# A change to a kernel

A Trainium2 kernel in raw Bass. Each change is traced through the code before it is run; then its result is given, and at the end why.

## The inputs

The reference program's inputs, by name, type and shape:

~~~text
x: float32 [128, 64, 1024]
itok_B_8_3872: int32 [128]
L0_cond_log_dt: float32 [64]
L0_cond_C: float32 [64, 64, 2]
L0_cond_log_A_real: float32 [64, 64]
L0_cond_A_imag: float32 [64, 64]
L0_cond_D: float32 [64]
L0_ffn_route_w: float32 [8, 1024]
L0_ffn_A: float32 [8, 16, 1024]
L0_ffn_Bw: float32 [8, 1024, 16]
~~~

## The kernel

This version passes the check below. Parts that the changes do not touch are left out, as marked.

~~~python
import concourse.bass as bass
import numpy as np
from concourse import mybir
from contextlib import ExitStack
F32 = mybir.dt.float32
F32R = mybir.dt.float32r
I32 = mybir.dt.int32
ALU = mybir.AluOpType
ACT = mybir.ActivationFunctionType
AX = mybir.AxisListType
P = 128
ROUND = 12582912.0
TURN = 6.283185
def conv_ffn_kernel(nc, x, lens, log_dt, Cw, log_A_real, A_imag, D, route_w, Aw, Bw, out):
    B, H, L = x.shape
    N = A_imag.shape[1]
    E, R, _ = Aw.shape
    ER = E * R
    NB = L // P
    NE = NB // 2
    Q = 2 * P
    NS = NE - 1
    NW = ER + E
# ... lines 24 to 28 left out
    with ctx:
# ... lines 30 to 33 left out
        def sem(name):
            return ctx.enter_context(nc.semaphore(name))
        ident = sb("ident", [P, P])
# ... lines 37 to 39 left out
        quarter = sb("quarter", [P, 1])
# ... lines 41 to 48 left out
        A_rev = sb("A_rev", [P, NB, P])
        route_rev = sb("route_rev", [E, NB, P])
        B_nat = sb("B_nat", [P, NB, ER])
        Wt = sb("Wt", [P, NB, NW])
# ... lines 53 to 57 left out
        V, VH, VL, RHO = range(4)
        LR, M0, M1, BR, CK = range(5)
        pack1 = sb("pack1", [H, 4, 2, N])
        pack2 = sb("pack2", [H, 5, 2, N])
        tab1 = sb("tab1", [P, 4, H])
        tab2 = sb("tab2", [P, 5, H])
        FIRST = 4
        RHO_PARTS = [(0, 2 * FIRST), (2 * FIRST, H - 2 * FIRST)]
# ... lines 66 to 76 left out
        em1 = sb("em1", [H, N])
# ... lines 78 to 80 left out
        err = sb("err", [H, N])
        turns_of = sb("turns_of", [H, 2, N])
        Lm1 = sb("Lm1", [H, 2, N])
        Lre = sb("Lre", [H, N])
        prod = sb("prod", [H, 2, 2, N])
        cprod = sb("cprod", [H, 2, 2, N])
        Craw = sb("Craw", [H, 2, N])
        CA = sb("CA", [H, 2, N])
        warm = sb("warm", [P, 1])
        phase = sb("phase", [H, 2, N])
        rr = sb("rr", [H, 2 * N])
        er = sb("er", [H, 2 * N])
        sine = sb("sine", [H, 2, N])
        sine_half = sb("sine_half", [H, 2, N])
        cm1 = sb("cm1", [H, 2, N])
# ... lines 96 to 121 left out
        Shi = [sb(f"Shi{s}", [P, NS * P], F32R) for s in range(2)]
        Slo = [sb(f"Slo{s}", [P, NS * P], F32R) for s in range(2)]
        Y = sb("Y", [P, 2, NE, P])
# ... lines 125 to 132 left out
        psX = [bank("psXe"), bank("psXo")]
        psY = [bank("psYe"), bank("psYo")]
        psS = bank("psS")
        psZ = bank("psZ")
        psO = [bank("psO0"), bank("psO1")]
# ... lines 138 to 143 left out
        in_D = sem("in_D")
# ... lines 145 to 147 left out
        pad_done = sem("pad_done")
        consts = sem("consts")
        cols_set = sem("cols_set")
        zero_row = sem("zero_row")
# ... lines 152 to 157 stand in the diff
        den_set = sem("den_set")
        rden_set = sem("rden_set")
        ca_set = sem("ca_set")
        g_set = sem("g_set")
        tabs_turned = sem("tabs_turned")
        tab_done = sem("tab_done")
        rho_done = sem("rho_done")
        mag_done = sem("mag_done")
# ... lines 166 to 171 stand in the diff
        blo_set = sem("blo_set")
        x_in = [sem(f"x_in{s}") for s in range(4)]
        k_out = [sem(f"k_out{s}") for s in range(2)]
        t_in = [sem(f"t_in{s}") for s in range(2)]
# ... lines 176 to 190 left out
        b_mm = sem("b_mm")
# ... lines 192 to 208 left out
        y_mm = sem("y_mm")
        y_masked = sem("y_masked")
# ... lines 211 to 236 left out
        EDGES = list(range(0, H + 1, FIRST))
        parts = [Part(k, EDGES[k], EDGES[k + 1]) for k in range(len(EDGES) - 1)]
# ... lines 239 to 243 left out
        def is_head(h, *numbers):
            return h.n in numbers
        def exponents(eng, start, n):
            heads = slice(start, start + n)
            eng.tensor_tensor(rho16[:, heads, :],
                              tab1[:, RHO, heads].rearrange("p (h a) -> p h a", a=1).to_broadcast([P, n, G16]),
                              grid16[:, :].rearrange("p (a g) -> p a g", a=1).to_broadcast([P, n, G16]),
# ... lines 251 to 258 stand in the diff
        def run_steps(step):
            for i in range(1, H + 1):
                step(lambda d, i=i: Head(i + d))
        def col(t, h):
# ... lines 263 to 266 left out
        def _(sp):
# ... lines 268 to 288 left out
            def store_half(h, j):
                need(sp, added, h.n * 2 + j + 1)
                half = slice(j * 512, (j + 1) * 512)
                sp.dma_start(bass.AP(out.tensor, h.n * L + j * 512, [[H * L, P], [1, 512]]),
                             ost[h.s2][:, half]).then_inc(o_out[h.s2], 16)
# ... lines 294 to 324 left out
        def _(pool):
            pool.memset(zeros[:, :], 0.0).then_inc(zero_row, 1)
            pool.memset(Dcol[:, :], 0.0).then_inc(zero_row, 1)
            pool.memset(ident[:, :], 0.0).then_inc(consts, 1)
# ... lines 329 to 346 left out
            ar, Ai = exps[:, 0:N], A_im[:, :]
            C_parts = C_nat[:, :, :].rearrange("h n c -> h c n")
            def over(t):
                return t.rearrange("h (a n) -> h a n", a=1).to_broadcast([H, 2, N])
            pool.wait_ge(in_par, 32)
            pool.tensor_tensor(sq[:, 1, :], Ai, Ai, ALU.mult).then_inc(g_set, 1)
            pool.tensor_tensor(cprod[:, 1, :, :], C_parts, over(Ai), ALU.mult).then_inc(g_set, 1)
            pool.wait_ge(exps_set, 1)
            pool.tensor_tensor(sq[:, 0, :], ar, ar, ALU.mult).then_inc(g_set, 1)
            pool.wait_ge(g_set, 3)
            pool.tensor_tensor(den[:, :], sq[:, 0, :], sq[:, 1, :], ALU.add).then_inc(den_set, 1)
            pool.tensor_tensor(cprod[:, 0, :, :], C_parts, over(ar), ALU.mult).then_inc(g_set, 1)
# ... lines 359 to 364 stand in the diff
            pool.wait_ge(g_set, 6)
            pool.wait_ge(tab_done, 1)
            def angle_steps(part):
                need(pool, turns_done, part.k * 4)
                need(pool, frac2_done, part.k * 2)
                for t, table in ((step_h, VH), (step_t, V), (step_l, VL)):
                    pool.tensor_tensor(t[:, 0:part.n, :],
                                       tab1[:, table, part.heads].rearrange("p (h a) -> p h a", a=1)
                                       .to_broadcast([P, part.n, G16]),
                                       grid16[:, :].rearrange("p (a g) -> p a g", a=1)
                                       .to_broadcast([P, part.n, G16]), ALU.mult).then_inc(steps_done, 1)
            def turn_parts(part):
# ... lines 377 to 379 left out
                pool.tensor_tensor(frac1[:, :, 0:part.n, :], whole[:, :, 0:part.n, :],
                                   turns_h[:, :, 0:part.n, :], ALU.subtract).then_inc(frac1_done, 1)
            def weigh(part):
                need(pool, wave_done, part.k + 1)
                pool.wait_ge(mag_done, 4 if part.k > 1 else 2)
                for table, half, size in ((coarse, 0, COARSE), (fine, 0, FINE), (fine, 1, FINE)):
                    pool.tensor_tensor(table[:, half, part.heads, :], wave[:, size, 0:part.n, :],
                                       mag[:, size, part.heads, :], ALU.mult).then_inc(weighed, 1)
            def g_table(h):
                need(pool, mirrored, 4 * sum(part.start <= h.n for part in parts))
                need(pool, grev_done, h.n)
                wide = [P, 2, G16, G16]
                pool.tensor_tensor(
                    both[:, :, :, :],
                    coarse[:, :, h.n, :].rearrange("p t (a b) -> p t a b", b=1).to_broadcast(wide),
                    fine[:, :, h.n, :].rearrange("p t (a b) -> p t a b", a=1).to_broadcast(wide),
                    ALU.mult).then_inc(both_done, 1)
                need(pool, both_done, h.n + 1)
                need(pool, b_mm, h.n - 1)
                need(pool, ghi_done, h.n - 1)
                need(pool, glo_done, h.n - 1)
                pool.tensor_tensor(Grev[h.s2][:, :], both[:, 0, :, :].rearrange("p a b -> p (a b)"),
                                   both[:, 1, :, :].rearrange("p a b -> p (a b)"), ALU.add).then_inc(grev_done, 1)
            def g_lo(h):
                need(pool, ghi_done, h.n + 1)
                need(pool, y_mm, (h.n - 3) * 2)
                pool.tensor_tensor(Glo[h.s4][:, :], Grev[h.s2][:, :], Ghi[h.s4][:, :].bitcast(F32),
                                   ALU.subtract).then_inc(glo_done, 1)
            def x_lo(h):
                need(pool, xeven_done, h.n + 1)
                need(pool, y_mm, (h.n - 1) * 2)
                pool.tensor_tensor(Xlo[h.s2][:, 0, :], xeven[:, :], Xhi[h.s2][:, 0, :].bitcast(F32),
                                   ALU.subtract).then_inc(xlo_even, 1)
            def s_lo(h):
                need(pool, shi_done, h.n + 1)
                need(pool, y_mm, (h.n - 1) * 2)
                pool.tensor_tensor(Slo[h.s2][:, :], Sf[h.s2][:, :], Shi[h.s2][:, :].bitcast(F32),
                                   ALU.subtract).then_inc(slo_done, 1)
            def step(head):
# ... lines 419 to 422 left out
                if part_at(head(4)):
                    weigh(part_at(head(4)))
                if head(3).there and not is_head(head(0), 1):
                    g_table(head(3))
                if head(0).there:
# ... lines 428 to 459 stand in the diff
        def _(act):
# ... lines 461 to 467 stand in the diff
                need(act, whole_done, part.k)
                for size, scale in ((COARSE, float(G16)), (FINE, 1.0)):
                    act.activation(turns_h[:, size, 0:part.n, :], step_h[:, 0:part.n, :], ACT.Identity,
                                   scale=scale, bias=quarter[:, :]).then_inc(turns_done, 1)
                    act.activation(turns_t[:, size, 0:part.n, :], step_t[:, 0:part.n, :], ACT.Identity,
                                   scale=scale, bias=quarter[:, :]).then_inc(turns_done, 1)
            def sines(part):
                need(act, frac_done, part.k + 1)
                need(act, weighed, part.k * 3)
                act.activation(wave[:, :, 0:part.n, :], fraction[:, :, 0:part.n, :], ACT.Sin,
                               scale=TURN).then_inc(wave_done, 1)
            def magnitudes(heads):
                act.activation(mag[:, COARSE, heads, :], rho16[:, heads, :], ACT.Exp,
                               scale=float(G16)).then_inc(mag_done, 1)
                act.activation(mag[:, FINE, heads, :], rho16[:, heads, :], ACT.Exp).then_inc(mag_done, 1)
            def mirror(part):
                need(act, weighed, part.k * 3 + 3)
                top, low = slice(0, N), slice(N, P)
                for table, to, half, fr, scale in ((coarse, low, 1, top, 1.0), (coarse, top, 1, low, -1.0),
                                                   (fine, low, 0, top, 1.0), (fine, top, 1, low, 1.0)):
                    act.activation(table[to, half, part.heads, :], table[fr, half if table is fine else 0, part.heads, :],
                                   ACT.Copy, scale=scale).then_inc(mirrored, 1)
            def g_hi(h):
                need(act, grev_done, h.n + 1)
                need(act, y_mm, (h.n - 3) * 2)
                act.activation(Ghi[h.s4][:, :], Grev[h.s2][:, :], ACT.Copy).then_inc(ghi_done, 1)
            def m_matrix(h):
                need(act, b_mm, h.n - 1)
                for j, table in enumerate((M0, M1)):
# ... lines 497 to 508 stand in the diff
                need(act, kraw_done, h.n * 2 + 2)
                need(act, k_turned, h.n - 1)
                act.activation(kcol[h.s2][:, 0, :, 0:1], kraw[h.s2][:, :].rearrange("p (j a) -> p j a", a=1),
                               ACT.Copy).then_inc(khi_done, 1)
                need(act, khi_done, h.n + 1)
                for j in range(2):
                    act.activation(kcol[h.s2][:, 1, j, 0:1], kcol[h.s2][:, 0, j, 0:1].bitcast(F32), ACT.Identity,
                                   scale=-1.0, bias=kraw[h.s2][:, j:j + 1]).then_inc(klo_done, 1)
            def x_hi(h, j):
                need(act, xt_done, h.n * 2 + j + 1)
                need(act, y_mm, (h.n - 1) * 2)
                act.activation(eo(Xhi[h.s2], j), psX[j][:, :], ACT.Copy).then_inc(xhi_done, 1)
            def x_even(h):
                need(act, xlo_even, h.n)
                act.activation(xeven[:, :], psX[0][:, :], ACT.Copy).then_inc(xeven_done, 1)
# ... lines 524 to 527 left out
            def first_state(h):
# ... lines 529 to 531 left out
                act.activation(Sf[h.s2][:, 0:P], psS[:, 0:P], ACT.Copy).then_inc(s0_copied, 1)
            def s_hi(h):
                need(act, s_carried, h.n * 2 + 2)
                need(act, y_mm, (h.n - 1) * 2)
                act.activation(Shi[h.s2][:, :], Sf[h.s2][:, :], ACT.Copy).then_inc(shi_done, 1)
            def w_hi(h):
                need(act, wh_turned, h.n + 1)
                need(act, up_mm, (h.n - 1) * 2)
                act.activation(whi[h.s2][:, :], psWh, ACT.Copy).then_inc(whi_done, 1)
            def step(head):
                if head(-2).there:
                    store(head(-2))
                if head(0).there:
                    first_state(head(0))
                if head(3).there:
                    m_matrix(head(3))
                if head(1).there:
# ... lines 549 to 554 stand in the diff
                    s_hi(head(0))
                if head(1).there:
                    x_even(head(1))
                if head(3).there and not is_head(head(0), 1):
                    g_hi(head(3))
                if part_at(head(7)):
                    turns(part_at(head(7)))
                if part_at(head(4)):
# ... lines 563 to 569 stand in the diff
                    magnitudes(slice(2 * FIRST, H))
                if part_at(head(5)):
# ... lines 572 to 627 stand in the diff
            count = [0]
            def link(ins, but=0):
                count[0] += 1
                ins.then_inc(v_set, 1)
                dve.wait_ge(v_set, count[0] - but)
            TS, TT, STT = dve.tensor_scalar, dve.tensor_tensor, dve.scalar_tensor_tensor
            LOG2E, LN2_HI, LN2_LO = 1.4426950408889634, 0.693359375, -2.12194440e-4
            TAYLOR = (1 / 720, 1 / 120, 1 / 24, 1 / 6, 0.5, 1.0)
            def horner(p, r, c):
                return STT(p, p, c, r, ALU.add, ALU.mult)
            v, k, r, p, t = (ex[:, j, 0:N + 1] for j in range(5))
            dve.memset(quarter[0:N, :], -0.25).then_inc(cols_set, 1)
            dve.memset(quarter[N:P, :], 0.0).then_inc(cols_set, 1)
# ... lines 641 to 649 left out
            link(horner(p, r, TAYLOR[0]))
            link(horner(p, r, TAYLOR[1]), 1)
            link(TS(t.bitcast(I32), k, 127.0, None, ALU.add), 1)
            link(horner(p, r, TAYLOR[2]), 1)
            link(TS(t.bitcast(I32), t.bitcast(I32), 23, None, ALU.logical_shift_left), 1)
            for c in TAYLOR[3:]:
                link(horner(p, r, c))
            STT(exps[:, :], p, 1.0, t, ALU.add, ALU.mult).then_inc(exps_set, 1)
# ... lines 658 to 663 stand in the diff
            inv = 1.0 / (2.0 * np.pi)
# ... lines 665 to 675 stand in the diff
            link(TT(w2[:, :], w[:, :], w1, ALU.subtract), 1)
            link(TS(k, k, ROUND, None, ALU.subtract), 1)
            link(TS(err[:, :], w1, c1, None, ALU.mult), 1)
            link(STT(r, k, -LN2_HI, v, ALU.mult, ALU.add), 1)
# ... lines 680 to 685 stand in the diff
            link(STT(err[:, :], w2[:, :], -c1, err[:, :], ALU.mult, ALU.add), 1)
# ... lines 687 to 697 stand in the diff
            link(TS(turns_of[:, :, :], turns_of[:, :, :], ROUND, None, ALU.subtract), 1)
            link(horner(p, r, TAYLOR[5]), 1)
# ... lines 700 to 705 stand in the diff
            TS(phase[:, :, :], phase[:, :, :], 0.5, -0.5, ALU.min, ALU.max).then_inc(phases_done, 1)
            dve.wait_ge(v_set, count[0])
            link(STT(er[:, :], p, 1.0, t, ALU.add, ALU.mult), 1)
            e1, e256 = er[:, 0:N], er[:, N:2 * N]
            dve.wait_ge(den_set, 1)
            dve.reciprocal(rden[:, :], den[:, :]).then_inc(rden_set, 1)
            dve.wait_ge(rden_set, 1)
# ... lines 713 to 720 stand in the diff
                dve.tensor_scalar(whole[:, :, 0:part.n, :], turns_t[:, :, 0:part.n, :], ROUND, ROUND,
                                  ALU.add, ALU.subtract).then_inc(whole_done, 1)
            def fractions(part):
                need(dve, frac1_done, part.k + 1)
                need(dve, frac_done, part.k)
                for size, scale in ((COARSE, float(G16)), (FINE, 1.0)):
                    dve.scalar_tensor_tensor(frac2[:, size, 0:part.n, :], step_l[:, 0:part.n, :], scale,
                                             frac1[:, size, 0:part.n, :], ALU.mult, ALU.add).then_inc(frac2_done, 1)
# ... lines 729 to 733 left out
            def x_lo(h):
                need(dve, xhi_done, h.n * 2 + 2)
                need(dve, y_mm, (h.n - 1) * 2)
                dve.tensor_tensor(eo(Xlo[h.s2], 1), psX[1][:, :], eo(Xhi[h.s2], 1).bitcast(F32),
                                  ALU.subtract).then_inc(xlo_odd, 1)
            def largest(h):
                need(dve, z_mm, h.n + 1)
                need(dve, gate_done, h.n)
                dve.reduce_max(top[:, :], psZ[:, 0:E], axis=AX.X).then_inc(top_done, 1)
# ... lines 743 to 746 left out
            def first_best(h):
                need(dve, rank_done, h.n + 1)
                dve.reduce_max(best[:, :], rank, axis=AX.X).then_inc(best_done, 1)
# ... lines 750 to 773 left out
            def turn_k(h):
                need(dve, klo_done, h.n * 2 + 2)
                need(dve, k_out[h.s2], h.half * 32)
                dve.transpose(krow[h.s2][:, :, :, :].rearrange("p t j w -> p (t j w)"),
                              kcol[h.s2][:, :, :, :].rearrange("p t j w -> p (t j w)").bitcast(F32)).then_inc(k_turned, 1)
            def b_lo(h):
                need(dve, bhi_done, h.n + 1)
                need(dve, s_mm, h.n - 1)
                dve.tensor_tensor(Blo[h.s2][:, :, :], psB[:, :, 0:P], Bhi[h.s2][:, :, :].bitcast(F32),
                                  ALU.subtract).then_inc(blo_done, 1)
            def w_lo(h):
                need(dve, whi_done, h.n + 1)
                need(dve, up_mm, (h.n - 1) * 2)
                dve.tensor_tensor(wlo[h.s2][:, :], psWh, whi[h.s2][:, :].bitcast(F32),
                                  ALU.subtract).then_inc(wlo_done, 1)
            def cut(h, j):
                need(dve, y_mm, h.n * 2 + j + 1)
                need(dve, z_mm, h.n)
                dve.tensor_tensor(Y[:, j, :, :].rearrange("p a b -> p (a b)"), psY[j][:, :],
                                  mask[:, j, :, :].rearrange("p a b -> p (a b)"),
                                  ALU.mult).then_inc(y_masked, 1)
            def add(h, j):
# ... lines 796 to 798 left out
                half = slice(j * 512, (j + 1) * 512)
                dve.tensor_tensor(ost[h.s2][:, half], psO[j][:, :], xt[h.s4][:, half],
                                  ALU.add).then_inc(added, 1)
            def step(head):
# ... lines 803 to 820 left out
                if head(-1).there:
                    add(head(-1), 0)
                    add(head(-1), 1)
                if part_at(head(7)):
                    whole_turns(part_at(head(7)))
                if part_at(head(6)):
# ... lines 827 to 857 stand in the diff
                       ALU.is_gt).then_inc(mask_done, 1)
# ... lines 859 to 883 stand in the diff
            clamp(parts[1])
            run_steps(step)
        @block.tensor
        def _(pe):
            def three(dst, pairs, first, last):
                n = 3 * len(pairs)
                i = 0
                for (ah, al), (bh, bl) in pairs:
                    for a, b in ((ah, bh), (ah, bl), (al, bh)):
                        mm = pe.matmul(dst, a, b, start=first and i == 0, stop=last and i == n - 1,
                                       skip_group_check=True)
                        i += 1
                return mm
            def turn_x(h, j):
                need(pe, x_in[h.s4], h.quarter * 16 + 16)
                need(pe, *((xlo_odd, h.n) if j else (xeven_done, h.n)))
                for c in range(NE):
                    at = (2 * c + j) * P
                    last = pe.transpose(psX[j][:, c * P:(c + 1) * P], xt[h.s4][:, at:at + P], ident[:, :])
# ... lines 903 to 908 stand in the diff
                        last = pe.matmul(psZ[:, 0:NW], Y[:, j, c, :], Wt[:, 2 * c + j, :],
                                         start=(j == 0 and c == 0), stop=(j == 1 and c == NE - 1),
                                         skip_group_check=True)
                last.then_inc(z_mm, 1)
            def bring(h):
                need(pe, xhi_done, h.n * 2 + 2)
                need(pe, xlo_even, h.n + 1)
                need(pe, xlo_odd, h.n + 1)
                need(pe, bhi_done, h.n + 1)
# ... lines 918 to 924 stand in the diff
                       for j in range(2)], True, True).then_inc(s_mm, 1)
            def inputs(h):
                need(pe, added, (h.n - 3) * 2 - 1)
# ... lines 928 to 930 left out
                for j in range(2):
                    last = pe.matmul(psB[:, j, :], Grev[h.s2][:, j * P:(j + 1) * P],
                                     Mx[h.s2][:, :], start=True, stop=True, skip_group_check=True)
                last.then_inc(b_mm, 1)
            def within(h, j):
# ... lines 936 to 953 stand in the diff
                pe.transpose(psWh, wh[:, :], ident[:, :]).then_inc(wh_turned, 1)
            def up(h, ahead):
                need(pe, whi_done, h.n + 1)
                need(pe, wlo_done, h.n + 1)
                if ahead.there:
                    need(pe, blo_done, ahead.n + 1)
                for j in range(2):
                    need(pe, added, h.n * 2 - 1 + j)
                    half = slice(j * 512, (j + 1) * 512)
# ... lines 963 to 965 left out
            def step(head):
# ... lines 967 to 973 left out
                if head(-1).there:
                    project(head(-1))
                if head(0).there:
                    within(head(0), 0)
                    within(head(0), 1)
                if head(-1).there:
                    turn_wh(head(-1))
                if head(0).there:
# ... lines 982 to 1006 stand in the diff
                cols = slice((c % 4) * P, (c % 4 + 1) * P)
# ... lines 1008 to 1025 stand in the diff
def kernel(**inputs):
    import numpy as _np
    import concourse.bacc as _bacc
    from concourse import mybir as _mybir
# ... lines 1030 to 1041 left out
~~~

## The check

Each version is built for the chip and then run in the instruction-level simulator with its race detector on. The run must end, and the outputs must be finite and agree with the reference within bounds. A version can fail by a data race, a semaphore race, a deadlock, NaN or inf, wrong values, a read of memory that it has not written, or a refusal by the build. The simulator fills memory that was never written with NaN and refuses most reads of bytes that still belong to an earlier tile. The race detector takes semaphore waits and drains, with what follows from them, as order. Queue order serves between TensorE's matmuls and transposes, except in the row-tile case below; on another engine it does not order a compute instruction's write after an earlier compute instruction's read, whatever the distance. It also counts as data races, when nothing orders them, two engines on one PSUM bank and 32-partition quadrant, reads included; two matmuls from different row tiles of one tiling mode into one bank and quadrant; and two Pool instructions in which different Q7 cores both read or both write the same 16 partitions, the cores being counted from each operand's start partition. A wait on an engine's compute instruction covers its earlier compute instructions. Most reads of SBUF or PSUM bytes last written under another tensor's name are refused, padding included.

## Change 1, to the kernel above

~~~diff
--- before.py
+++ after.py
@@ -152,6 +152,9 @@
         v_set = sem("v_set")
         phases_done = sem("phases_done")
         sines_done = sem("sines_done")
+        rho_packed = sem("rho_packed")
+        rho_turned = sem("rho_turned")
+        rho_tab = sem("rho_tab")
         pack1_done = sem("pack1_done")
         pack2_done = sem("pack2_done")
         exps_set = sem("exps_set")
@@ -166,6 +169,7 @@
         mask_done = sem("mask_done")
         rev_done = sem("rev_done")
         w_turned = sem("w_turned")
+        route_turned = sem("route_turned")
         w_done = sem("w_done")
         b_turned = sem("b_turned")
         bhi_set = sem("bhi_set")
@@ -251,8 +255,7 @@
                               ALU.mult).then_inc(rho_done, 1)
         def weights():
             return [(Wt[:, 0:4, E:NW], psZ[:, :].rearrange("p (c w) -> p c w", w=P)),
-                    (Wt[:, 4:8, E:NW], psO[1][:, :].rearrange("p (c w) -> p c w", w=P)),
-                    (Wt[:, :, 0:E], psS[:, 0:NB * E].rearrange("p (c w) -> p c w", w=E))]
+                    (Wt[:, 4:8, E:NW], psO[1][:, :].rearrange("p (c w) -> p c w", w=P))]
         def need(eng, s, count):
             if count > 0:
                 eng.wait_ge(s, count)
@@ -359,6 +362,8 @@
             pool.wait_ge(g_set, 4)
             pool.tensor_tensor(Craw[:, 0, :], cprod[:, 0, 0, :], cprod[:, 1, 1, :], ALU.subtract).then_inc(g_set, 1)
             pool.tensor_tensor(Craw[:, 1, :], cprod[:, 0, 1, :], cprod[:, 1, 0, :], ALU.add).then_inc(g_set, 1)
+            pool.wait_ge(rho_tab, 1)
+            exponents(pool, *RHO_PARTS[0])
             pool.wait_ge(in_A, 16)
             pool.tensor_copy(A_rev[:, :, :],
                              A_nat[:, :].rearrange("p (c l) -> p c l", l=P)[:, :, ::-1]).then_inc(rev_done, 1)
@@ -428,32 +433,31 @@
                     s_lo(head(0))
                 if head(1).there:
                     x_lo(head(1))
-                if head(3).there and is_head(head(0), 1):
+                if is_head(head(0), 1):
+                    g_lo(head(1))
+                    weigh(parts[1])
                     g_table(head(3))
+                    g_lo(head(2))
                 if head(3).there:
                     g_lo(head(3))
             first = [Head(n) for n in range(4)]
-            exponents(pool, *RHO_PARTS[0])
             angle_steps(parts[0])
-            x_lo(first[0])
             turn_parts(parts[0])
             pool.wait_ge(rden_set, 2)
             pool.tensor_tensor(CA[:, :, :], Craw[:, :, :], over(rden[:, :]), ALU.mult).then_inc(ca_set, 1)
             pool.wait_ge(mag_done, 2)
             weigh(parts[0])
             g_table(first[0])
+            x_lo(first[0])
             g_table(first[1])
             g_lo(first[0])
             g_table(first[2])
             angle_steps(parts[1])
-            g_lo(first[1])
             s_lo(first[0])
             x_lo(first[1])
+            g_lo(first[1])
+            g_table(first[3])
             turn_parts(parts[1])
-            g_table(first[3])
-            g_lo(first[2])
-            weigh(parts[1])
-            g_lo(first[3])
             angle_steps(parts[2])
             run_steps(step)
         @block.scalar
@@ -461,7 +465,7 @@
             with nc.allow_non_contiguous_dma(reason="64 numbers"):
                 act.dma_start(logs[:, N:N + 1], log_dt.rearrange("(h a) -> h a", a=1)).then_inc(in_logs, 16)
             act.wait_ge(cols_set, 4)
-            act.activation(warm[:, :], quarter[:, :], ACT.Sin)
+            act.activation(warm[:, :], quarter[:, :], ACT.Exp)
             def turns(part):
                 need(act, steps_done, part.k * 3 + 3)
                 need(act, frac1_done, part.k)
@@ -497,12 +501,14 @@
                     act.activation(Mx[h.s2][:, j * N:(j + 1) * N], twin[:, j * N:(j + 1) * N], ACT.Copy,
                                    scale=col(tab2[:, table, :], h)).then_inc(mx_done, 1)
                 act.activation(Mx[h.s2][:, P:P + 1], col(tab2[:, CK, :], h), ACT.Copy).then_inc(mx_done, 1)
-            def b_hi(h):
+            def k_raw(h):
                 need(act, b_mm, h.n + 1)
                 need(act, klo_done, (h.n - 1) * 2)
                 act.activation(kraw[h.s2][:, 0:1], psB[:, 0, P:P + 1], ACT.Copy).then_inc(kraw_done, 1)
                 act.activation(kraw[h.s2][:, 1:2], psB[:, 1, P:P + 1], ACT.Identity,
                                bias=Dcol[:, h.n:h.n + 1]).then_inc(kraw_done, 1)
+            def b_hi(h):
+                need(act, b_mm, h.n + 1)
                 need(act, s_mm, h.n - 1)
                 act.activation(Bhi[h.s2][:, :, :], psB[:, :, 0:P], ACT.Copy).then_inc(bhi_done, 1)
             def k_split(h):
@@ -549,6 +555,7 @@
                     x_hi(head(1), 0)
                     x_hi(head(1), 1)
                 if head(2).there:
+                    k_raw(head(2))
                     b_hi(head(2))
                     k_split(head(2))
                 if head(0).there:
@@ -563,7 +570,10 @@
                     mirror(part_at(head(4)))
                 if head(-1).there:
                     w_hi(head(-1))
-                if head(3).there and is_head(head(0), 1):
+                if is_head(head(0), 1):
+                    g_hi(head(1))
+                    mirror(parts[1])
+                    g_hi(head(2))
                     g_hi(head(3))
                 if is_head(head(0), 2):
                     act.wait_ge(rho_done, 2)
@@ -572,56 +582,62 @@
                     sines(part_at(head(5)))
             first = [Head(n) for n in range(4)]
             x_hi(first[0], 0)
+            act.wait_ge(rho_turned, 1)
+            act.activation(tab1[:, RHO, :], psS[:, 0:H], ACT.Copy).then_inc(rho_tab, 1)
             x_hi(first[0], 1)
+            act.wait_ge(rho_done, 1)
+            magnitudes(slice(0, 2 * FIRST))
+            act.activation(warm[:, :], quarter[:, :], ACT.Sin)
+            act.wait_ge(tabs_turned, 1)
+            act.activation(tab1[:, 0:RHO, :], psY[0][:, 0:RHO * H].rearrange("p (t h) -> p t h", h=H),
+                           ACT.Copy).then_inc(tab_done, 1)
+            turns(parts[0])
+            act.wait_ge(phases_done, 1)
+            act.activation(sine[:, :, :], phase[:, :, :], ACT.Sin, scale=TURN).then_inc(sines_done, 1)
+            act.activation(sine_half[:, :, :], phase[:, :, :], ACT.Sin, scale=TURN / 2).then_inc(sines_done, 1)
+            sines(parts[0])
             x_even(first[0])
+            mirror(parts[0])
             act.wait_ge(in_rw, 16)
             act.activation(route_rev[:, :, :], route_nat[:, :].rearrange("p (c l) -> p c l", l=P)[:, :, ::-1],
                            ACT.Copy).then_inc(rev_done, 1)
-            act.wait_ge(tabs_turned, 1)
-            act.activation(tab1[:, :, :], psY[0][:, 0:4 * H].rearrange("p (t h) -> p t h", h=H),
-                           ACT.Copy).then_inc(tab_done, 1)
-            act.wait_ge(phases_done, 1)
-            act.activation(sine[:, :, :], phase[:, :, :], ACT.Sin, scale=TURN).then_inc(sines_done, 1)
-            act.activation(sine_half[:, :, :], phase[:, :, :], ACT.Sin, scale=TURN / 2).then_inc(sines_done, 1)
-            turns(parts[0])
-            act.wait_ge(rho_done, 1)
-            magnitudes(slice(0, 2 * FIRST))
-            sines(parts[0])
-            for dst, src in weights():
-                act.wait_ge(w_turned, 1)
-                act.activation(dst, src, ACT.Copy).then_inc(w_done, 1)
-            mirror(parts[0])
             act.wait_ge(tabs_turned, 2)
             act.activation(tab2[:, :, :], psX[0][:, 0:5 * H].rearrange("p (t h) -> p t h", h=H),
                            ACT.Copy).then_inc(tab_done, 1)
             act.wait_ge(tab_done, 2)
             m_matrix(first[0])
+            m_matrix(first[1])
+            act.wait_ge(in_D, 16)
+            k_raw(first[0])
+            k_split(first[0])
+            b_hi(first[0])
+            act.wait_ge(route_turned, 1)
+            act.activation(Wt[:, :, 0:E], psS[:, 0:NB * E].rearrange("p (c w) -> p c w", w=E),
+                           ACT.Copy).then_inc(w_done, 1)
             for j in range(2):
                 act.wait_ge(b_turned, j + 1)
                 act.activation(Bw_hi[:, j * 512:(j + 1) * 512], psY[j][:, :],
                                ACT.Copy).then_inc(bhi_set, 1)
-            act.wait_ge(in_D, 16)
-            b_hi(first[0])
-            k_split(first[0])
             g_hi(first[0])
-            m_matrix(first[1])
             first_state(first[0])
             x_hi(first[1], 0)
             x_hi(first[1], 1)
+            x_even(first[1])
+            k_raw(first[1])
             b_hi(first[1])
+            s_hi(first[0])
             k_split(first[1])
-            s_hi(first[0])
+            m_matrix(first[2])
             g_hi(first[1])
-            x_even(first[1])
-            turns(parts[1])
-            m_matrix(first[2])
+            for dst, src in weights():
+                act.wait_ge(w_turned, 1)
+                act.activation(dst, src, ACT.Copy).then_inc(w_done, 1)
+            k_raw(first[2])
             b_hi(first[2])
             k_split(first[2])
-            g_hi(first[2])
+            turns(parts[1])
+            m_matrix(first[3])
             sines(parts[1])
-            m_matrix(first[3])
-            g_hi(first[3])
-            mirror(parts[1])
             run_steps(step)
         @block.vector
         def _(dve):
@@ -658,6 +674,9 @@
             dve.wait_ge(exps_set, 1)
             dve.wait_ge(in_par, 32)
             ar, dt, Ai = exps[:, 0:N], exps[:, N:N + 1], A_im[:, :]
+            def over(t):
+                return t.rearrange("h (a n) -> h a n", a=1).to_broadcast([H, 2, N])
+            TS(pack1[:, RHO, :, :], over(ar), dt, -1.0, ALU.mult, ALU.mult).then_inc(rho_packed, 1)
             link(TS(rr[:, 0:N], ar, dt, -1.0, ALU.mult, ALU.mult), 1)
             link(TS(w[:, :], Ai, dt, None, ALU.mult))
             v, k, r, p, t = (ex[:, j, :] for j in range(5))
@@ -665,11 +684,11 @@
             c1 = float(np.round(inv * 2**14) / 2**14)
             c2 = float(np.round((inv - c1) * 2**27) / 2**27)
             c3 = float(inv - c1 - c2)
-            V0, VH0, VL0, rho = (pack1[:, j, 0, :] for j in (V, VH, VL, RHO))
+            V0, VH0, VL0 = (pack1[:, j, 0, :] for j in (V, VH, VL))
             w1, v1 = w12[:, :].bitcast(F32), v12[:, :].bitcast(F32)
             scales = (1.0, float(Q))
             link(TS(rr[:, N:2 * N], rr[:, 0:N], float(Q), None, ALU.mult), 1)
-            link(TS(V0, w[:, :], inv, None, ALU.mult), 1)
+            link(TS(pack1[:, V, :, :], over(w[:, :]), inv, None, ALU.mult), 1)
             link(TS(v, rr[:, :], 88.0, -87.0, ALU.min, ALU.max), 1)
             link(dve.tensor_copy(w12[:, :], w[:, :]), 1)
             link(TS(k, v, LOG2E, ROUND, ALU.mult, ALU.add), 1)
@@ -680,6 +699,7 @@
             link(dve.tensor_copy(v12[:, :], V0), 1)
             link(STT(r, k, -LN2_LO, r, ALU.mult, ALU.add), 1)
             link(TT(err[:, :], v1, err[:, :], ALU.subtract), 1)
+            link(dve.tensor_copy(pack1[:, VH, :, :], over(v1)), 1)
             link(TS(p, r, 1.0 / 5040, None, ALU.mult), 1)
             link(STT(err[:, :], w1, -c2, err[:, :], ALU.mult, ALU.add), 1)
             link(horner(p, r, TAYLOR[0]), 1)
@@ -687,11 +707,9 @@
             link(horner(p, r, TAYLOR[1]), 1)
             link(STT(err[:, :], w2[:, :], -c2, err[:, :], ALU.mult, ALU.add), 1)
             link(horner(p, r, TAYLOR[2]), 1)
-            link(STT(VL0, w1, -c3, err[:, :], ALU.mult, ALU.add), 1)
-            link(dve.tensor_copy(VH0, v1), 1)
-            link(dve.tensor_copy(rho, rr[:, 0:N]), 1)
-            link(horner(p, r, TAYLOR[3]))
-            dve.tensor_copy(pack1[:, :, 1, :], pack1[:, :, 0, :]).then_inc(pack1_done, 1)
+            dve.wait_ge(v_set, count[0])
+            STT(pack1[:, VL, :, :], over(w1), -c3, over(err[:, :]), ALU.mult, ALU.add).then_inc(pack1_done, 1)
+            link(horner(p, r, TAYLOR[3]), 1)
             for j, e in enumerate(scales):
                 link(TS(turns_of[:, j, :], V0, e, ROUND, ALU.mult, ALU.add), 1)
             link(horner(p, r, TAYLOR[4]), 1)
@@ -700,6 +718,7 @@
             for j, e in enumerate(scales):
                 link(STT(phase[:, j, :], VH0, e, turns_of[:, j, :], ALU.mult, ALU.subtract), 1)
             link(TS(t.bitcast(I32), k, 127.0, None, ALU.add), 1)
+            dve.wait_ge(pack1_done, 1)
             for j, e in enumerate(scales):
                 link(STT(phase[:, j, :], VL0, -e, phase[:, j, :], ALU.mult, ALU.add), 1)
             link(TS(t.bitcast(I32), t.bitcast(I32), 23, None, ALU.logical_shift_left), 1)
@@ -713,8 +732,6 @@
             TS(rden[:, :], rden[:, :], -2.0, None, ALU.mult).then_inc(rden_set, 1)
             dve.wait_ge(consts, 9)
             dve.wait_ge(tab_done, 1)
-            def over(t):
-                return t.rearrange("h (a n) -> h a n", a=1).to_broadcast([H, 2, N])
             def whole_turns(part):
                 need(dve, turns_done, part.k * 4 + 4)
                 need(dve, frac1_done, part.k)
@@ -827,31 +844,32 @@
                     fractions(part_at(head(6)))
                     clamp(part_at(head(6)))
             first = [Head(n) for n in range(4)]
+            whole_turns(parts[0])
             dve.wait_ge(v_set, count[0])
             dve.wait_ge(sines_done, 2)
             link(TT(Lm1[:, 1, :], e1, sine[:, 0, :], ALU.mult), 1)
             link(STT(cm1[:, :, :], sine_half[:, :, :], -2.0, sine_half[:, :, :], ALU.mult, ALU.mult), 1)
-            link(TT(pack2[:, BR, 0, :], sine[:, 1, :], e256, ALU.mult), 1)
+            fractions(parts[0])
+            dve.wait_ge(v_set, count[0])
             link(TT(em1[:, :], e1, cm1[:, 0, :], ALU.mult), 1)
-            whole_turns(parts[0])
-            link(STT(pack2[:, LR, 0, :], cm1[:, 1, :], 1.0, e256, ALU.add, ALU.mult), 1)
-            link(STT(Lm1[:, 0, :], e1, -1.0, em1[:, :], ALU.add, ALU.add), 1)
-            fractions(parts[0])
             clamp(parts[0])
+            dve.wait_ge(v_set, count[0])
+            link(STT(Lm1[:, 0, :], e1, -1.0, em1[:, :], ALU.add, ALU.add))
+            link(STT(pack2[:, LR, :, :], over(cm1[:, 1, :]), 1.0, over(e256), ALU.add, ALU.mult), 1)
             dve.wait_ge(ca_set, 1)
             link(TT(prod[:, 1, :, :], CA[:, :, :], over(Lm1[:, 1, :]), ALU.mult), 1)
+            link(TT(prod[:, 0, :, :], CA[:, :, :], over(Lm1[:, 0, :]), ALU.mult), 1)
             link(TS(Lre[:, :], Lm1[:, 0, :], 1.0, None, ALU.add), 1)
-            link(TT(prod[:, 0, :, :], CA[:, :, :], over(Lm1[:, 0, :]), ALU.mult))
             link(TT(pack2[:, CK, 0, :], prod[:, 0, 0, :], prod[:, 1, 1, :], ALU.subtract), 1)
-            link(TT(pack2[:, CK, 1, :], prod[:, 0, 1, :], prod[:, 1, 0, :], ALU.add))
-            link(dve.tensor_copy(pack2[:, LR, 1, :], pack2[:, LR, 0, :]), 1)
-            link(TS(pack2[:, BR, 1, :], pack2[:, BR, 0, :], -1.0, None, ALU.mult), 1)
-            link(TT(prod[:, 0, :, :], pack2[:, CK, :, :], over(Lre[:, :]), ALU.mult), 1)
-            link(TT(prod[:, 1, :, :], pack2[:, CK, :, :], over(Lm1[:, 1, :]), ALU.mult))
-            link(TT(pack2[:, M0, 0, :], prod[:, 0, 0, :], prod[:, 1, 1, :], ALU.subtract), 1)
-            link(TT(pack2[:, M1, 0, :], prod[:, 0, 1, :], prod[:, 1, 0, :], ALU.add))
-            dve.tensor_copy(pack2[:, M0, 1, :], pack2[:, M1, 0, :]).then_inc(pack2_done, 1)
-            TS(pack2[:, M1, 1, :], pack2[:, M0, 0, :], -1.0, None, ALU.mult).then_inc(pack2_done, 1)
+            link(TT(pack2[:, CK, 1, :], prod[:, 0, 1, :], prod[:, 1, 0, :], ALU.add), 1)
+            link(TT(pack2[:, BR, 0, :], sine[:, 1, :], e256, ALU.mult), 1)
+            link(STT(pack2[:, BR, 1, :], sine[:, 1, :], -1.0, e256, ALU.mult, ALU.mult), 1)
+            link(TT(cprod[:, 0, :, :], pack2[:, CK, :, :], over(Lre[:, :]), ALU.mult), 1)
+            link(TT(cprod[:, 1, :, :], pack2[:, CK, :, :], over(Lm1[:, 1, :]), ALU.mult))
+            for table, half, a, b, op in ((M0, 0, (0, 0), (1, 1), ALU.subtract), (M1, 0, (0, 1), (1, 0), ALU.add),
+                                          (M0, 1, (0, 1), (1, 0), ALU.add), (M1, 1, (1, 1), (0, 0), ALU.subtract)):
+                TT(pack2[:, table, half, :], cprod[:, a[0], a[1], :], cprod[:, b[0], b[1], :],
+                   op).then_inc(pack2_done, 1)
             def masks(start, stop):
                 for c in range(start, stop):
                     TS(mask[:, c % 2, c // 2, :], lens_f[:, :], posn[:, c:c + 1], None,
@@ -859,25 +877,24 @@
             x_lo(first[0])
             dve.wait_ge(in_len, 16)
             link(dve.tensor_copy(lens_f[:, :], lens_i[:, :]))
-            dve.wait_ge(tab_done, 1)
-            exponents(dve, *RHO_PARTS[1])
+            masks(0, 3)
+            turn_k(first[0])
+            b_lo(first[0])
+            dve.wait_ge(tab_done, 2)
             for j in range(2):
                 dve.wait_ge(bhi_set, j + 1)
                 TT(Bw_lo[:, j * 512:(j + 1) * 512], psY[j][:, :],
                    Bw_hi[:, j * 512:(j + 1) * 512].bitcast(F32), ALU.subtract).then_inc(blo_set, 1)
-            turn_k(first[0])
-            b_lo(first[0])
-            masks(0, 4)
-            dve.wait_ge(tab_done, 2)
             carry(first[0])
             x_lo(first[1])
+            b_lo(first[1])
             turn_k(first[1])
-            b_lo(first[1])
-            masks(4, NB)
+            exponents(dve, *RHO_PARTS[1])
+            masks(3, NB)
             whole_turns(parts[1])
             dve.wait_ge(mask_done, NB)
+            b_lo(first[2])
             turn_k(first[2])
-            b_lo(first[2])
             cut(first[0], 0)
             cut(first[0], 1)
             fractions(parts[1])
@@ -903,6 +920,8 @@
                 last.then_inc(xt_done, 1)
             def project(h):
                 need(pe, wlo_done, h.n)
+                if is_head(h, 0):
+                    pe.wait_ge(w_done, 3)
                 for j in range(2):
                     need(pe, y_masked, h.n * 2 + j + 1)
                     for c in range(NE):
@@ -918,7 +937,7 @@
                 need(pe, blo_done, h.n + 1)
                 need(pe, s_carried, h.n * 2)
                 if is_head(h, 0):
-                    pe.wait_ge(w_done, 3)
+                    pe.wait_ge(w_done, 1)
                 w = NS * P
                 three(psS[:, 0:w],
                       [((Bhi[h.s2][:, j, :], Blo[h.s2][:, j, :]), (Xhi[h.s2][:, j, 0:w], Xlo[h.s2][:, j, 0:w]))
@@ -936,18 +955,23 @@
                 need(pe, t_in[h.s2], h.half * 16 + 16)
                 K = [(T[h.s4][:, 0, j * P:(j + 1) * P], T[h.s4][:, 1, j * P:(j + 1) * P]) for j in (1, 0)]
                 X = [(Xhi[h.s2][:, j, :], Xlo[h.s2][:, j, :]) for j in range(2)]
+                need(pe, y_masked, h.n * 2 - 1 + j)
+                products = [(K[0], X[j])] + [(K[1], X[0])] * j
                 if is_head(h, 0):
-                    pe.wait_ge(blo_set, j + 1)
-                need(pe, y_masked, h.n * 2 - 1 + j)
-                three(psY[j][:, :], [(K[0], X[j])] + [(K[1], X[0])] * j, True, False)
+                    three(psY[j][:, :], products, False, True).then_inc(y_mm, 1)
+                else:
+                    three(psY[j][:, :], products, True, False)
             def from_states(h):
                 need(pe, shi_done, h.n + 1)
                 need(pe, slo_done, h.n + 1)
                 need(pe, glo_done, h.n + 1)
                 for j in range(2):
                     G = tuple(g[h.s4][:, (1 - j) * P:(2 - j) * P] for g in (Ghi, Glo))
-                    three(psY[j][:, P:512], [(G, (Shi[h.s2][:, :], Slo[h.s2][:, :]))],
-                          False, True).then_inc(y_mm, 1)
+                    S = (Shi[h.s2][:, :], Slo[h.s2][:, :])
+                    if is_head(h, 0):
+                        three(psY[j][:, P:512], [(G, S)], True, False)
+                    else:
+                        three(psY[j][:, P:512], [(G, S)], False, True).then_inc(y_mm, 1)
             def turn_wh(h):
                 need(pe, wh_done, h.n + 1)
                 need(pe, wlo_done, h.n)
@@ -982,25 +1006,29 @@
                     from_states(head(0))
                 if head(-1).there:
                     up(head(-1), head(2))
-            def turn_tables(pack, bank_, n):
-                for t in range(n):
-                    last = pe.transpose(bank_[:, t * H:(t + 1) * H],
+            def turn_tables(pack, tables, bank_):
+                for i, t in enumerate(tables):
+                    last = pe.transpose(bank_[:, i * H:(i + 1) * H],
                                         pack[:, t, :, :].rearrange("h a n -> h (a n)"), ident[0:H, 0:H])
-                last.then_inc(tabs_turned, 1)
+                return last
+            def keep_warm(bank_, n):
+                for _ in range(n):
+                    pe.matmul(bank_[:, 0:P], ident[:, :], ident[:, :], start=True, stop=True, skip_group_check=True)
             first = [Head(n) for n in range(3)]
             pe.wait_ge(consts, 9)
             turn_x(first[0], 0)
+            pe.wait_ge(rho_packed, 1)
+            turn_tables(pack1, [RHO], psS).then_inc(rho_turned, 1)
             turn_x(first[0], 1)
             pe.wait_ge(pack1_done, 1)
-            turn_tables(pack1, psY[0], 4)
-            pe.wait_ge(rev_done, 2)
+            turn_tables(pack1, [V, VH, VL], psY[0]).then_inc(tabs_turned, 1)
+            pe.wait_ge(rev_done, 1)
             for c in range(NB):
                 cols = slice((c % 4) * P, (c % 4 + 1) * P)
-                pe.transpose((psO[1] if c // 4 else psZ)[:, cols], A_rev[:, c, :], ident[:, :])
-            for c in range(NB):
-                last = pe.transpose(psS[:, c * E:(c + 1) * E], route_rev[:, c, :],
-                                    ident[0:E, 0:E])
+                last = pe.transpose((psO[1] if c // 4 else psZ)[:, cols], A_rev[:, c, :], ident[:, :])
             last.then_inc(w_turned, 1)
+            pe.wait_ge(rho_tab, 1)
+            keep_warm(psS, 2)
             pe.wait_ge(in_B, 16 * E)
             pe.wait_ge(tab_done, 1)
             for c in range(NB):
@@ -1008,18 +1036,28 @@
                 last = pe.transpose(psY[c // 4][:, cols], B_nat[:, c, :], ident[:, :])
                 if c % 4 == 3:
                     last.then_inc(b_turned, 1)
-            pe.wait_ge(pack2_done, 2)
+            pe.wait_ge(pack2_done, 4)
             pe.wait_ge(xeven_done, 1)
-            turn_tables(pack2, psX[0], 5)
+            turn_tables(pack2, [LR, M0, M1, BR, CK], psX[0]).then_inc(tabs_turned, 1)
+            pe.wait_ge(rev_done, 2)
+            for c in range(NB):
+                last = pe.transpose(psS[:, c * E:(c + 1) * E], route_rev[:, c, :],
+                                    ident[0:E, 0:E])
+            last.then_inc(route_turned, 1)
+            keep_warm(psO[0], 3)
             inputs(first[0])
+            pe.wait_ge(w_done, 1)
+            keep_warm(psS, 2)
             bring(first[0])
             turn_x(first[1], 0)
             turn_x(first[1], 1)
             inputs(first[1])
+            pe.wait_ge(blo_set, 2)
+            keep_warm(psY[0], 8)
+            from_states(first[0])
             within(first[0], 0)
             within(first[0], 1)
             inputs(first[2])
-            from_states(first[0])
             run_steps(step)
 _INS = ['x', 'itok_B_8_3872', 'L0_cond_log_dt', 'L0_cond_C', 'L0_cond_log_A_real', 'L0_cond_A_imag',
         'L0_cond_D', 'L0_ffn_route_w', 'L0_ffn_A', 'L0_ffn_Bw']
~~~

### Trace

**1. The diff, in order.**
- New semaphores: rho_packed, rho_turned, rho_tab, route_turned.
- weights() loses its route entry.
- Pool: exponents part 0 moves ahead of A_rev; x_lo, g_lo, g_table and weigh are reordered; step 1 gains g_lo(2), weigh(parts[1]), g_table(4), g_lo(3).
- Act: warm is written twice; b_hi is split into k_raw and b_hi; RHO is copied from psS; the rest is reordered; step 1 gains g_hi(2), mirror(parts[1]), g_hi(3).
- DVE: pack1 is written through over(); the pack2 algebra uses cprod; masks split 0..3 and 3..NB; exponents part 1 moves later.
- PE: project and bring wait on different w_done counts; head 0 runs from_states before within; turn_tables takes a list; keep_warm writes psS, psO[0], psY[0]; A and route transposes are separated.

**2. RHO path.** DVE writes `pack1[:, RHO, :, :]` as ar*dt*-1 in both halves, after exps_set and in_par. PE waits rho_packed 1 and transposes into psS[:, 0:H]. Act waits rho_turned 1, copies to tab1 RHO and increments rho_tab. Pool waits rho_tab 1, then reads tab1 and grid16. The writer of grid16 is left out. Any earlier Pool write is covered by `pool.wait_ge(g_set, 4)`, and earlier DVE writes are covered through rho_packed. No cycle forms, since consts and exps_set come before all of it.

**3. Can rho_done 1 be met by the wrong engine?** Pool increments first. DVE's exponents now follows turn_k(first[1]), which needs klo_done 4, issued by Act after `magnitudes(slice(0, 2 * FIRST))`. The DVE increment is therefore after Act's wait for 1.

**4. Can rev_done 1 be met by route_rev while A_rev is unfinished?** PE now waits for 1, and both Pool and Act increment. Act's route_rev stands after mirror(parts[0]), which needs weighed 3. Pool's weigh(parts[0]) is behind A_rev on its queue, and a wait on it covers A_rev. So value 1 is always Pool's and value 2 Act's. PE waits for 2 before reading route_rev.

**5. DVE pack1.** V is written through over(w) after w's full wait. v12 is copied from V0; STT r follows with link 1, so v12 is complete before err and VH read it. The VH copy finishes before STT err is issued. Before VL stands `dve.wait_ge(v_set, count[0])`, so w1 and err are complete. VL increments pack1_done and not v_set; its later reader in phase is behind `dve.wait_ge(pack1_done, 1)`. horner 3 reads p from horner 2, already waited. horner 4 comes two instructions after horner 3. The final turns_of subtraction follows horner 4, whose link leaves turns j=1 complete. All four tables have both halves.

**6. DVE pack2.** cm1 is waited before em1; em1 is waited before Lm1[0]; Lm1[0] has a full link. CK0 reads prod[0], finished once Lre's link has passed. cprod[0] reads CK[1] with BR0 and BR1 between. Is cprod still read by Pool? Craw's instructions precede the ca_set increment on Pool, and DVE waits ca_set 1. The last loop gives M0 = (c00-c11, c01+c10) and M1 = (c01+c10, c11-c00), matching the old copy and negation. pack2_done reaches 4 and PE waits for 4.

**7. Reversed accumulation for head 0.** PE waits blo_set 2, so Act and DVE have read both psY banks. keep_warm sets bits on psY[0] columns 0:128. from_states writes `psY[j][:, P:512]` with start=True; the Trainium skill's PSUM page says that clears the bits of the whole 2 KiB bank over the written quadrants. Columns 0:128 are left clear and 128:512 set. within then writes 0:512 with start=False: the first matmul overwrites 0:128 and adds on 128:512, later ones add everywhere. j=1 is the same without keep_warm. y_mm becomes 1 after within j=0 and 2 after j=1, so cut(0, j) sees a finished bank and the X, S and G buffers are free at 2. Head 1's within waits y_masked 1 and 2. The values agree.

**8. Other banks.** psS: RHO is read before keep_warm by rho_tab 1. Route transposes follow on PE, and Act reads them after route_turned. PE waits w_done 1 before keep_warm and bring. psZ and psO[1]: Act reads them up to w_done 3; project(0) waits for 3, and up(0) is behind it. psX[0]: PE waits xeven_done 1 before pack2; turn_x(1) is behind bhi_done 1, which follows Act's tab2 copy. psO[0]: keep_warm precedes its first use there. The placement of psB and lines 928-930 are left out; k_raw remains ahead of b_hi on Act, so a wait on bhi_done or blo_done still covers it.

**9. The second warm write.** Between the two writes Act waits rho_done 1. Pool issued that after rho_tab, an Act instruction later than the first write. They are ordered.

**10. Prologue progress.** Act turns(parts[0]) needs steps_done 3 from Pool. DVE whole_turns needs turns_done 4. Pool turn_parts follows, then DVE fractions and clamp, Act sines, Pool weigh, Act mirror, and g_table(0). Act k_raw(0) needs b_mm 1; PE reaches inputs(0) without w_done. Act then gives w_done 1 and PE enters bring(0). DVE supplies turn_k(0), b_lo(0), then carry(0); Act s_hi(0); Pool s_lo(0). The three waits of from_states are met: glo_done 1 comes from g_lo(0), after g_hi(0). within(0) needs T from turn_k(0), through SP lines left out.

**11. Middle part.** inputs(2) needs tables 2: g_table(2) needs b_mm 1, ghi_done 1, glo_done 1, and m_matrix(2) needs b_mm 1. k_raw(2) then gets b_mm 3, and turns(parts[1]) reaches turns_done 8. DVE whole_turns, b_lo(2), turn_k(2), cut(0), fractions and clamp give frac_done 2 for sines. Pool g_lo(1) has g_hi(1) before; g_table(3) needs ghi and glo 2, both met.

**12. Step 1 and later.** Before its new block, Act needs b_mm 4 for k_raw(3); inputs(3) has grev_done 4 from the prologue. from_states(1) needs glo_done 2, also met. Pool then runs g_lo(2), weigh(1), g_table(4), g_lo(3), g_lo(4); Act runs g_hi(2), mirror(1), g_hi(3), g_hi(4). g_table(4) asks mirrored 8, b_mm 3, ghi_done 3 and glo_done 3, all supplied. g_hi(4) asks y_mm 2. Step 2's from_states(2) needs glo_done 3. weighed reaches 6 before sines(parts[2]) in step 3. In the last steps the is_head(…, 1) branches are false.

**13. Weighing.** No fault remains in the printed lines. The riskiest new access is within(0) adding with start=False after from_states; the start=True matmul there, clearing the whole bank behind `pe.wait_ge(blo_set, 2)`, closes it. The next is rev_done 1, closed by mirror's wait on weighed 3. The remaining doubt lies in unseen waits. The forecast is that the version passes.

Verdict before the run: it passes the check (chance of passing: 83 in 100).

### Result

The version passed the check.

## Why change 1 passed

A near version failed with a data race:

~~~text
RaceCondition: Single-core race (core 0)
READ(cm1) without proper synchronization with prior op WRITE(cm1) which is DVE instruction #62, but this READ is only synchronized with DVE instructions through #61.
Prior Instruction I-4916 : DVE TensorScalarPtr wait:S[v_set]>=49 out=[dt.float32@cm1_set:[[128, 64], [1, 128]]] in=[dt.float32@sine_half_set:[[128, 64], [1, 128]], -2, dt.float32@sine_half_set:[[128, 64], [1, 128]]] op0=AluOpType.mult reverse0=False op1=AluOpType.mult reverse1=False apply_transpose=False is_tensor_scalar_addr=False is_scalar_tensor_tensor=True is_tensor_tensor_scan=False negate_second_output=False  update:S[v_set]++1
[cut]
~~~

From that version to this one:

~~~diff
--- before.py
+++ after.py
@@ -851,6 +851,8 @@
             link(STT(cm1[:, :, :], sine_half[:, :, :], -2.0, sine_half[:, :, :], ALU.mult, ALU.mult), 1)
             fractions(parts[0])
-            link(TT(em1[:, :], e1, cm1[:, 0, :], ALU.mult))
+            dve.wait_ge(v_set, count[0])
+            link(TT(em1[:, :], e1, cm1[:, 0, :], ALU.mult), 1)
             clamp(parts[0])
+            dve.wait_ge(v_set, count[0])
             link(STT(Lm1[:, 0, :], e1, -1.0, em1[:, :], ALU.add, ALU.add))
             link(STT(pack2[:, LR, :, :], over(cm1[:, 1, :]), 1.0, over(e256), ALU.add, ALU.mult), 1)
@@ -957,8 +959,5 @@
                 products = [(K[0], X[j])] + [(K[1], X[0])] * j
                 if is_head(h, 0):
-                    for part, opens in ((slice(0, P), True), (slice(P, 512), False)):
-                        last = three(psY[j][:, part], [(t, (xh[:, part], xl[:, part])) for t, (xh, xl) in products],
-                                     opens, True)
-                    last.then_inc(y_mm, 1)
+                    three(psY[j][:, :], products, False, True).then_inc(y_mm, 1)
                 else:
                     three(psY[j][:, :], products, True, False)
~~~

The easiest place to break is the DVE chain around `cm1`. The write is `link(STT(cm1[:, :, :], ...), 1)`. With `but=1`, `link` waits only for `count[0] - 1`, so the write of `cm1` itself is not yet waited for. `fractions(parts[0])` follows; it waits on `frac1_done` and increments `frac2_done`, so it adds nothing on `v_set`. This version then has `dve.wait_ge(v_set, count[0])` ahead of the `em1` product, and a second one after `clamp(parts[0])`, before `Lm1[:, 0, :]` reads `em1`.

The near version lacked the first wait. Its message names the `cm1` write as DVE #62 and says the read is synchronized only through #61, the one-instruction gap that `but=1` leaves. The rule, that DVE queue order does not cover a read after a write, comes from the check and the message. The Trainium skill's VectorE page agrees, but says one intervening DVE op removed the stale read, and `fractions` puts two there; harm on a chip is not run.

The near version also split `within` for head 0 and opened columns 0:P with start=True. Since `from_states(first[0])` runs first, the PSUM page's whole-bank clearing would likely drop the state sums; not run, as the race came first. `three(psY[j][:, :], products, False, True)` keeps them.

The trace in hindsight. The forecast was right. Step 6 decided it with "cm1 is waited before em1; em1 is waited before Lm1[0]"; the first half is what the near version lacked (its full `link` on `em1` gave the second), though no line was quoted. Step 7 traced the written bits of `psY` correctly: columns 0:128 clear, 128:512 set, then start=False matmuls.

Step 1 lists `g_table(4)` among what Pool's step 1 gains, but the kernel before the change already ran `g_table(head(3))` there under `is_head(head(0), 1)`; nothing later rests on that. Step 5 has one wrong count: "horner 4 comes two instructions after horner 3". Two `turns_of` instructions stand between, so it is the third after; the ordering holds.

Step 13 put the `psY` accumulation and `rev_done` first and left out `cm1`. Steps 2, 8 and 10 lean on left-out lines (grid16's writer, `psB`, the SP loads); the pass settles those for the simulator.

To carry over. When a DVE chain using `link(..., 1)` is reordered or gets instructions that count on another semaphore, check that each reader of the last linked result has a wait reaching the full `count[0]`.
